# Splitting the Winograd tap matmuls of the first convolution into two row parts per PSUM bank

A Trainium2 kernel in raw Bass, reviewed for correctness before it was run.

## The reference

~~~python
import numpy as np
import jax
import jax.numpy as jnp
def _softmax(x, axis=-1):
    return jax.nn.softmax(x, axis=axis)
def _gelu(x):
    return jax.nn.gelu(x, approximate=True)
def _silu(x):
    return jax.nn.silu(x)
def _sigmoid(x):
    return jax.nn.sigmoid(x)
def _layernorm(x, axis=-1, eps=1e-5):
    m = jnp.mean(x, axis=axis, keepdims=True)
    v = jnp.var(x, axis=axis, keepdims=True)
    return (x - m) / jnp.sqrt(v + eps)
def _scatter_add(tgt, idx, src, axis=0):
    return tgt.at[idx].add(src)
def _segment_sum(src, seg, n):
    return jax.ops.segment_sum(src, seg, n)
kernel_name = 'mk_conv_preact_d2_conv_nchw128_1a9ae1'
def setup_inputs(seed: int = 0):
    np.random.seed(seed)
    _w = jnp.asarray
    def _rec_inputs():
        import jax
        import jax.numpy as jnp
        _gk = jax.random.key(seed)
        x = 7.22e-05 + 1 * jax.random.normal(jax.random.fold_in(_gk, 1), (16, 128, 64, 64), jnp.float32)
        return x
    x = _rec_inputs()
    def _L0_conv_setup():
        import jax, jax.numpy as jnp
        import numpy as np
        INPUT_BITS = 8
        OUT_PREC_BITS = 8
        OUT_RANGE_BITS = 4
        VMAX = 0.6
        CUR_SCALE = 0.01
        CUBIC = 0.1
        KH, KW = (3, 3)
        SH, SW = (1, 1)
        PAD = 1
        WP = 4
        B, CIN, COUT, F, T = (16, 128, 128, 64, 64)
        def dac(x):
            levels = 2.0 ** (INPUT_BITS - 1) - 1.0
            return jnp.round(jnp.clip(x, -1.0, 1.0) * levels) / levels * VMAX
        def adc(y):
            step = 2.0 ** (-OUT_PREC_BITS)
            qmax = 2.0 ** OUT_RANGE_BITS
            return jnp.clip(jnp.round(y * CUR_SCALE / step) * step, -qmax, qmax)
        def unfold2d(v, kh, kw, sh, sw):
            _, _, Tin, Fin = v.shape
            Tp = (Tin - kh) // sh + 1
            Fp = (Fin - kw) // sw + 1
            rows = []
            for i in range(kh):
                cols = []
                for j in range(kw):
                    cols.append(v[:, :, i:i + (Tp - 1) * sh + 1:sh, j:j + (Fp - 1) * sw + 1:sw])
                rows.append(jnp.stack(cols, axis=-1))
            return jnp.stack(rows, axis=-2)
        key = jax.random.key(seed)
        k1, k2, k3, k4 = jax.random.split(key, 4)
        return {'x': jax.random.normal(k1, (B, CIN, F, T), dtype=jnp.float32), 'g_pos': jax.random.uniform(k2, (WP - 1, COUT, CIN, KH, KW), dtype=jnp.float32), 'g_neg': jax.random.uniform(k3, (WP - 1, COUT, CIN, KH, KW), dtype=jnp.float32), 'bias': jax.random.normal(k4, (COUT,), dtype=jnp.float32), 'input_factor': jnp.float32(1.0), 'output_factor': jnp.float32(0.05)}
    _L0_conv_all = _L0_conv_setup()
    _L0_conv_in = {k: v for k, v in _L0_conv_all.items() if k in ('g_pos', 'g_neg', 'bias', 'input_factor', 'output_factor', )}
    del _L0_conv_all
    def _L1_conv_setup():
        import jax, jax.numpy as jnp
        import numpy as np
        BS, C, H, W = (4, 128, 64, 64)
        IC = C // 2
        key = jax.random.key(seed)
        k0, k1, k2, k3, k4, k5 = jax.random.split(key, 6)
        s_in = 1.0 / np.sqrt(C)
        s_ic = 1.0 / np.sqrt(IC)
        return {'x': jax.random.normal(k0, (BS, C, H, W), dtype=jnp.float32), 'Wq': jax.random.normal(k1, (IC, C), dtype=jnp.float32) * s_in, 'Wk': jax.random.normal(k2, (IC, C), dtype=jnp.float32) * s_in, 'Wv': jax.random.normal(k3, (IC, C), dtype=jnp.float32) * s_in, 'B': jax.random.normal(k4, (IC, IC), dtype=jnp.float32) * 0.02, 'Wm': jax.random.normal(k5, (C, IC), dtype=jnp.float32) * s_ic}
    _L1_conv_all = _L1_conv_setup()
    _L1_conv_in = {k: v for k, v in _L1_conv_all.items() if k in ('Wq', 'Wk', 'Wv', 'B', 'Wm', )}
    del _L1_conv_all
    return {
        "x": x,
        "L0_conv_g_pos": _L0_conv_in["g_pos"],
        "L0_conv_g_neg": _L0_conv_in["g_neg"],
        "L0_conv_bias": _L0_conv_in["bias"],
        "L0_conv_input_factor": _L0_conv_in["input_factor"],
        "L0_conv_output_factor": _L0_conv_in["output_factor"],
        "L1_conv_Wq": _L1_conv_in["Wq"],
        "L1_conv_Wk": _L1_conv_in["Wk"],
        "L1_conv_Wv": _L1_conv_in["Wv"],
        "L1_conv_B": _L1_conv_in["B"],
        "L1_conv_Wm": _L1_conv_in["Wm"],
    }
def reference(x, L0_conv_g_pos, L0_conv_g_neg, L0_conv_bias, L0_conv_input_factor, L0_conv_output_factor, L1_conv_Wq, L1_conv_Wk, L1_conv_Wv, L1_conv_B, L1_conv_Wm):
    import jax
    import jax.numpy as jnp
    def _L0_conv_ref(x, g_pos, g_neg, bias, input_factor, output_factor):
        import jax, jax.numpy as jnp
        import numpy as np
        INPUT_BITS = 8
        OUT_PREC_BITS = 8
        OUT_RANGE_BITS = 4
        VMAX = 0.6
        CUR_SCALE = 0.01
        CUBIC = 0.1
        KH, KW = (3, 3)
        SH, SW = (1, 1)
        PAD = 1
        WP = 4
        B, CIN, COUT, F, T = (16, 128, 128, 64, 64)
        def dac(x):
            levels = 2.0 ** (INPUT_BITS - 1) - 1.0
            return jnp.round(jnp.clip(x, -1.0, 1.0) * levels) / levels * VMAX
        def adc(y):
            step = 2.0 ** (-OUT_PREC_BITS)
            qmax = 2.0 ** OUT_RANGE_BITS
            return jnp.clip(jnp.round(y * CUR_SCALE / step) * step, -qmax, qmax)
        def unfold2d(v, kh, kw, sh, sw):
            _, _, Tin, Fin = v.shape
            Tp = (Tin - kh) // sh + 1
            Fp = (Fin - kw) // sw + 1
            rows = []
            for i in range(kh):
                cols = []
                for j in range(kw):
                    cols.append(v[:, :, i:i + (Tp - 1) * sh + 1:sh, j:j + (Fp - 1) * sw + 1:sw])
                rows.append(jnp.stack(cols, axis=-1))
            return jnp.stack(rows, axis=-2)
        v = dac(x * input_factor)
        v = jnp.swapaxes(v, -2, -1)
        v = jnp.pad(v, ((0, 0), (0, 0), (PAD, PAD), (PAD, PAD)))
        patches = unfold2d(v, KH, KW, SH, SW)
        fv = patches + CUBIC * patches ** 3
        g = g_pos - g_neg
        outs = [jnp.einsum('bctfyx,ocyx->btfo', fv, g[i]) for i in range(WP - 1)]
        mem_out = adc(outs[-1])
        for i, bit in enumerate(reversed(range(WP - 1))):
            mem_out = mem_out + adc(outs[i]) * 2.0 ** bit
        mem_out = mem_out * output_factor
        result = mem_out + bias
        return jnp.transpose(result, (0, 3, 2, 1))
    def _L1_conv_ref(x, Wq, Wk, Wv, B, Wm):
        import jax, jax.numpy as jnp
        import numpy as np
        BS, C, H, W = (4, 128, 64, 64)
        IC = C // 2
        bs, c, h, w = x.shape
        xf = x.reshape(bs, c, h * w)
        q = jnp.einsum('jc,bct->bjt', Wq, xf)
        k = jnp.einsum('jc,bct->bjt', Wk, xf)
        v = jnp.einsum('jc,bct->bjt', Wv, xf)
        ek = jnp.exp(k)
        eB = jnp.exp(B)
        num = jnp.einsum('ji,bit->bjt', eB, ek * v)
        den = jnp.einsum('ji,bit->bjt', eB, ek)
        out = q * (num / den)
        out = jnp.einsum('oj,bjt->bot', Wm, out)
        return out.reshape(bs, c, h, w)
    def _gn(v, G=32, eps=1e-5):
        B_, C_, H_, W_ = v.shape
        g = v.reshape(B_, G, C_ // G, H_, W_)
        m = jnp.mean(g, axis=(2, 3, 4), keepdims=True)
        s = jnp.var(g, axis=(2, 3, 4), keepdims=True)
        return ((g - m) / jnp.sqrt(s + eps)).reshape(v.shape)
    def _ln_c(v, eps=1e-6):
        m = jnp.mean(v, axis=1, keepdims=True)
        s = jnp.var(v, axis=1, keepdims=True)
        return (v - m) / jnp.sqrt(s + eps)
    def _ln_t(v, eps=1e-5):
        m = jnp.mean(v, axis=-1, keepdims=True)
        s = jnp.var(v, axis=-1, keepdims=True)
        return (v - m) / jnp.sqrt(s + eps)
    def _to_tokens(v):
        B_, C_, H_, W_ = v.shape
        return v.reshape(B_, C_, H_ * W_).transpose(0, 2, 1)
    def _from_tokens(t, like):
        B_, C_, H_, W_ = like.shape
        return t.transpose(0, 2, 1).reshape(B_, C_, H_, W_)
    x = x + _L0_conv_ref(_gn(x), L0_conv_g_pos, L0_conv_g_neg, L0_conv_bias, L0_conv_input_factor, L0_conv_output_factor)
    x = x + _L1_conv_ref(_gn(x), L1_conv_Wq, L1_conv_Wk, L1_conv_Wv, L1_conv_B, L1_conv_Wm)
    return x
_drawn_inputs = setup_inputs
def setup_inputs(seed=0):
    import zlib
    import numpy as np
    out = dict(_drawn_inputs(seed))
    spreads = {}
    factors = {'L0_conv_g_pos': 7.296, 'L0_conv_g_neg': 7.311, 'L1_conv_B': 8.0}
    for name, (base, spread) in spreads.items():
        noise = np.random.default_rng([zlib.crc32(name.encode()), seed]).standard_normal(out[name].shape)
        drawn = base * np.exp(spread * noise) if base else spread * noise
        out[name] = jnp.asarray(drawn.astype(out[name].dtype))
    for name, factor in factors.items():
        out[name] = (out[name] * factor).astype(out[name].dtype)
    return out
~~~

## The kernel before

This version passed the check below.

Parts that the change does not touch are left out, as marked.

~~~python
from contextlib import ExitStack
import concourse.bass as bass
from concourse import mybir
ALU = mybir.AluOpType
ACT = mybir.ActivationFunctionType
F32 = mybir.dt.float32
F16 = mybir.dt.float16
I16 = mybir.dt.int16
P = 128
B, H, W = 16, 64, 64
NP = 3
IC = 64
GROUP = 4
EPS = 1e-5
ROWS = 16
NG = H // ROWS
PX = ROWS * W
HALF = PX // 2
TP = ROWS // 2
STEPS = NG * NP
LAYER2 = 4
LAST_ORDER = (("keys_values", 0), ("keys_values", 1), ("sums", 0), ("keys_values", 2), ("sums", 1),
              ("keys_values", 3), ("queries", 0), ("sums", 2), ("queries", 1), ("sums", 3), ("queries", 2),
              ("mix", 0), ("queries", 3), ("mix", 1), ("mix", 2), ("mix", 3))
UNSPLIT = 2
LEVELS = 127.0
C = 0.6 / LEVELS
ALPHA = 0.1 * C * C
KAPPA = 1023.0 / (LEVELS + ALPHA * LEVELS ** 3)
WSCALE = 64.0
STEP = 2.0 ** -8
ADC = C * 0.01 / STEP / (KAPPA * WSCALE)
CLIP = 16.0 / STEP
ROUND = 1.5 * 2.0 ** 23
ROOT = (KAPPA * ALPHA) ** 0.5
def conv_layers_kernel(nc, x, g_pos, g_neg, bias, in_factor, out_factor, Wq, Wk, Wv, Bm, Wm, out):
    x_v = x.rearrange("b c h w -> c b (h w)")
    out_v = out.rearrange("b c h w -> c b (h w)")
    gp_v = g_pos.rearrange("i o c y x -> o i (c y x)")
    gn_v = g_neg.rearrange("i o c y x -> o i (c y x)")
    ctx = ExitStack()
    with ctx:
        def sb(name, shape, dt=F32):
            return ctx.enter_context(nc.sbuf_tensor(name, shape, dt))
        def sem(name):
            return ctx.enter_context(nc.semaphore(name))
        xs = [sb(f"xs{i}", [P, H * W]) for i in range(2)]
        x1 = sb("x1", [P, 2, H * W])
        fh = sb("fh", [P, H + 2, W], F16)
        fl = sb("fl", [P, H + 2, W], F16)
        T = [sb(f"T{i}", [P, 2, 4, H // 2, W], F16) for i in range(2)]
        TH = [t[:, 0] for t in T]
        TL = [t[:, 1] for t in T]
        WH = sb("WH", [P, NP, 3, 4, P], F16)
        WL = sb("WL", [P, NP, 3, 4, P], F16)
        lv = [sb(f"lv{i}", [P, PX]) for i in range(2)]
        q16 = [sb(f"q16{i}", [P, PX], I16) for i in range(2)]
        nn = sb("nn", [P, PX], F16)
        m2 = sb("m2", [P, HALF])
        uall = sb("uall", [P, NP, PX], I16)
        u = [uall[:, i, :] for i in range(NP)]
        nn2 = u[0].bitcast(F16)
        zf = sb("zf", [P, HALF])
        last_t = T[0][:, :, :, :, :].rearrange("p a b c d -> p (a b c d)")
        last_f = fh[:, :, :].rearrange("p r w -> p (r w)")
        def work(name, dt, size):
            own = sb(name, [P, size], dt)
            half_words = size * (2 if dt == F32 else 1)
            out = [own[:, :]]
            for k in range(1, NG):
                src, at = (last_f, free_f) if name in ("sa", "sb") else (last_t, free_t)
                piece = src[:, at[0]:at[0] + half_words]
                out.append(piece.bitcast(F32) if dt == F32 else piece)
                at[0] += half_words
            return out
        free_t, free_f = [0], [0]
        zh = work("zh", F16, PX)
        zl = work("zl", F16, PX)
        ek = work("ek", F32, HALF)
        ekv = work("ekv", F32, HALF)
        rec = work("rec", F32, HALF)
        sa = work("sa", F16, HALF)
        sbb = work("sb", F16, HALF)
        wm32 = m2[:, 0:P]
        def two(name, shape):
            return [sb(f"{name}{i}", shape) for i in range(2)]
        st12 = two("st", [P, 2 * NG, 6])
        mv = two("mv", [P, 2])
        gin = two("gin", [P, GROUP + 1])
        gst = two("gst", [P, 6])
        gmv = two("gmv", [P, 2])
        gv = two("gv", [P, 1])
        rs = two("rs", [P, 1])
        sc1 = sb("sc1", [P, 1])
        bi1 = sb("bi1", [P, 1])
        bi2 = sb("bi2", [P, 1])
        wqkv = [sb(f"wqkv{i}", [P, 3 * IC], F16) for i in range(2)]
        eb2 = sb("eb2", [P, P])
        wmh = sb("wmh", [P, P], F16)
        wml = [sb(f"wml{i}", [P, P], F16) for i in range(2)]
        ident = sb("ident", [P, P])
        gsum = sb("gsum", [P, P])
        mask = sb("mask", [P, GROUP])
        mask_made = sem("mask_made")
        mhalf = sb("mhalf", [P, 1])
        bcol = sb("bcol", [P, 1])
        inf = sb("inf", [P, 1])
        outf = sb("outf", [P, 1])
        fin = sb("fin", [P, 1])
        CK = P * 9
        gp = x1[:, 0, 0:NP * CK]
        gn = x1[:, 1, 0:NP * CK]
        halves = T[1][:, 0, 0, :, :].rearrange("p a b -> p (a b)")[:, 0:4 * P].bitcast(F32)
        halves = halves.rearrange("p (k c) -> p k c", k=2)
        wqk_in, wv_in, bm_in, wm_in = (x1[:, 1, NP * CK + n * P:NP * CK + (n + 1) * P] for n in range(4))
        pairs = [ctx.enter_context(nc.psum_tensor(f"pair{i}", [P, 2, HALF], F32)) for i in range(3)]
        L = [ctx.enter_context(nc.psum_tensor(f"L{i}", [P, HALF], F32)) for i in range(2)]
        banks = [[t[:, :] for t in L]] + [[t[:, 0, :], t[:, 1, :]] for t in pairs]
        loaded = [sem(f"loaded{g}") for g in range(NG)]
        stored = [sem(f"stored{g}") for g in range(NG)]
        g_loaded = [sem(f"g_loaded{i}") for i in range(NP)]
        small_loaded = sem("small_loaded")
        factors_loaded = sem("factors_loaded")
        pads_zero = sem("pads_zero")
        consts_made = sem("consts_made")
        factor_scaled = sem("factor_scaled")
        const_step = sem("const_step")
        w_diff0 = sem("w_diff0")
        w_diff = sem("w_diff")
        w_turned = sem("w_turned")
        w_high = sem("w_high")
        w_done = sem("w_done")
        zeroed = sem("zeroed")
        b_exp = sem("b_exp")
        small_turned = sem("small_turned")
        small_high = sem("small_high")
        small_done = sem("small_done")
        mid_ready = sem("mid_ready")
        m2_copied = sem("m2_copied")
        mid_mixed = sem("mid_mixed")
        conv_ready = sem("conv_ready")
        rounded = sem("rounded")
        clipped = sem("clipped")
        clipped_last = sem("clipped_last")
        summed = sem("summed")
        combined = sem("combined")
        biased = sem("biased")
        first_done = sem("first_done")
        leveled = sem("leveled")
        quantised = sem("quantised")
        squared = sem("squared")
        f_ready = sem("f_ready")
        fh_ready = sem("fh_ready")
        fl_ready = sem("fl_ready")
        th_ready = sem("th_ready")
        tl_ready = sem("tl_ready")
        first_rows = sem("first_rows")
        stats_in = [sem("stats_in0"), sem("stats_in1")]
        aggregated = [sem("aggregated0"), sem("aggregated1")]
        spread = [sem("spread0"), sem("spread1")]
        grouped = [sem("grouped0"), sem("grouped1")]
        gstats = [sem("gstats0"), sem("gstats1")]
        gmean = [sem("gmean0"), sem("gmean1")]
        gvar = [sem("gvar0"), sem("gvar1")]
        pool_step = [sem("pool_step0"), sem("pool_step1")]
        scale_made = sem("scale_made")
        scale_ready = sem("scale_ready")
        z_scale = sem("z_scale")
        zf_ready = sem("zf_ready")
        zl_ready = sem("zl_ready")
        zh_ready = sem("zh_ready")
        last_zf = sem("last_zf")
        last_zl = sem("last_zl")
        kv_ready = sem("kv_ready")
        exp_ready = sem("exp_ready")
        ekv_ready = sem("ekv_ready")
        nd_ready = sem("nd_ready")
        rec_ready = sem("rec_ready")
        ratio_ready = sem("ratio_ready")
        q_ready = sem("q_ready")
        o_ready = sem("o_ready")
        o_high = sem("o_high")
        o_low = sem("o_low")
        mix_ready = sem("mix_ready")
        second_done = sem("second_done")
        wm_ready = sem("wm_ready")
        def waits_apart(eng, *waits):
            values = [v if isinstance(v, int) else eng.to_reg(v) for _, v in waits]
            eng.wait_ge(consts_made, 1)
            for (s, _), v in zip(waits, values):
                eng.wait_ge(s, v)
        def turn_bank(n):
            return L[n - 6][:, :] if n in (6, 7) else pairs[min(n, 5) // 2][:, min(n, 5) % 2, :]
        def winograd_rows(eng, f, t, g, which=range(4)):
            d = [f[:, g * ROWS + k:g * ROWS + k + ROWS - 1:2, :] for k in range(4)]
            rows = slice(g * TP, (g + 1) * TP)
            for k in which:
                a, b, op = ((0, 2, ALU.subtract), (1, 2, ALU.add), (2, 1, ALU.subtract), (3, 1, ALU.subtract))[k]
                last = eng.tensor_tensor(t[:, k, rows, :], d[a], d[b], op)
            return last
        block = ctx.enter_context(nc.Block())
        def integers(image, q):
            return nn2 if isinstance(image, int) and image == 0 and q == 1 else nn[:, :]
        def nth(image, per_image, m, back=0):
            return image * per_image + (m + 1 - back * per_image)
        def phases(eng, phase):
            phase(0, 0, (False, False, True, True))
            phase(1, 1, (False, True, True, True))
            with eng.Fori(2, B - 3, 2) as p:
                phase(p, 0, (True, True, True, True))
                phase(p + 1, 1, (True, True, True, True))
            phase(B - 2, 0, (True, True, True, True))
            phase(B - 1, 1, (True, True, True, False))
            phase(B, 0, (True, True, False, False))
        @block.sync
        def _(sp):
            def load(image, parity, g):
                cols = slice(g * PX, (g + 1) * PX)
                sp.dma_start(xs[parity][:, cols].rearrange("p (a n) -> p a n", a=1),
                             x_v[:, bass.ds(image, 1), cols]).then_inc(loaded[g], 16)
            def store(image, parity, k):
                sp.wait_ge(second_done, nth(image, NG, k))
                cols = slice(k * PX, (k + 1) * PX)
                sp.dma_start(out_v[:, bass.ds(image, 1), cols],
                             x1[:, parity, cols].rearrange("p (a n) -> p a n", a=1)
                             ).then_inc(stored[k], 16)
            load(0, 0, 0)
            sp.dma_start(inf[:, :], in_factor.partition_broadcast(P)).then_inc(factors_loaded, 16)
            sp.dma_start(bcol[:, :], bias.rearrange("(c a) -> c a", a=1)).then_inc(factors_loaded, 16)
            sp.dma_start(outf[:, :], out_factor.partition_broadcast(P)).then_inc(factors_loaded, 16)
            for g in range(1, NG):
                load(0, 0, g)
            for i in range(NP):
                sp.dma_start(gp[:, i * CK:(i + 1) * CK], gp_v[:, i, :]).then_inc(g_loaded[i], 16)
                sp.dma_start(gn[:, i * CK:(i + 1) * CK], gn_v[:, i, :]).then_inc(g_loaded[i], 16)
            sp.dma_start(wqk_in[0:IC, :], Wq).then_inc(small_loaded, 16)
            sp.dma_start(wqk_in[IC:P, :], Wk).then_inc(small_loaded, 16)
            sp.dma_start(wv_in[0:IC, :], Wv).then_inc(small_loaded, 16)
            sp.wait_ge(zeroed, 1)
            sp.dma_start(bm_in[0:IC, 0:IC], Bm).then_inc(small_loaded, 16)
            sp.dma_start(bm_in[IC:P, IC:P], Bm).then_inc(small_loaded, 16)
            sp.dma_start(wm_in[:, 0:IC], Wm).then_inc(small_loaded, 16)
            sp.dma_start(wm_in[:, IC:P], Wm).then_inc(small_loaded, 16)
            for g in range(NG - 1):
                sp.wait_ge(stats_in[0], g + 1)
                load(1, 1, g)
            def phase(p, parity, images):
                prev2, prev, cur, nxt = images
                if nxt:
                    if prev:
                        sp.wait_ge(first_done, nth(p - 1, NG, NG - 1))
                    else:
                        sp.wait_ge(stats_in[0], NG)
                    load(p + 1, 1 - parity, NG - 1)
                for g in range(NG):
                    if nxt and g < NG - 1 and not (isinstance(p, int) and p + 2 >= B):
                        sp.wait_ge(first_done, nth(p, NG, g))
                        load(p + 2, parity, g)
                    if prev:
                        store(p - 1, 1 - parity, g)
            phases(sp, phase)
            for k in range(NG):
                sp.wait_ge(stored[k], 16 * B)
        @block.tensor
        def _(pe):
            def turn_plane(i):
                if i:
                    pe.wait_ge(w_diff, i)
                else:
                    pe.wait_ge(w_diff0, 1)
                if i == NP - 1:
                    pe.wait_ge(gvar[0], 1)
                d = gp[:, i * CK:(i + 1) * CK].rearrange("p (c y x) -> p y x c", y=3, x=3)
                one, half, minus = ident[:, :], halves[:, 0, :], halves[:, 1, :]
                for y in range(3):
                    n = i * 3 + y
                    if n == 8:
                        pe.wait_ge(w_done, 6)
                    for j, terms in enumerate((((0, one),), ((0, half), (2, half), (1, half)),
                                               ((0, half), (2, half), (1, minus)), ((2, one),))):
                        for k, (x, eye) in enumerate(terms):
                            last = nc.tensor.matmul(turn_bank(n)[:, j * P:(j + 1) * P], d[:, y, x], eye,
                                                    start=k == 0, stop=k == len(terms) - 1)
                    last.then_inc(w_turned, 1)
            def turn_small():
                pe.wait_ge(small_loaded, 16 * 7)
                pe.wait_ge(w_done, 9)
                nc.tensor.transpose(L[0][:, 0:P], wqk_in, ident[:, :])
                nc.tensor.transpose(L[0][:, P:P + IC], wv_in[0:IC, :], ident[0:IC, 0:IC])
                nc.tensor.transpose(L[1][:, 0:P], bm_in, ident[:, :])
                nc.tensor.transpose(L[1][:, P:2 * P], wm_in, ident[:, :]).then_inc(small_turned, 1)
            def taps(out, plane, parity, g, j, fresh):
                rows = slice(g * TP, (g + 1) * TP)
                out = out.rearrange("p (t w) -> p t w", w=W)
                for y, lo, hi in ((1, 0, W), (0, 1, W), (2, 0, W - 1)):
                    wh, wl = WH[:, plane, y, j, :], WL[:, plane, y, j, :]
                    th, tl = (t[parity][:, j, rows, y - 1 + lo:y - 1 + hi] for t in (TH, TL))
                    to = out[:, :, lo:hi]
                    nc.tensor.matmul(to, wh, th, start=fresh and y == 1, stop=False, skip_group_check=True)
                    nc.tensor.matmul(to, wh, tl, start=False, stop=False, skip_group_check=True)
                    last = nc.tensor.matmul(to, wl, th, start=False, stop=y == 2, skip_group_check=True)
                return last
            def middle(p, parity, n, j, first_image):
                g, i = divmod(n, NP)
                if j == 1:
                    if i == 0 and first_image and g == 0:
                        pe.wait_ge(first_rows, 1)
                    elif i == 0:
                        pe.wait_ge(th_ready, nth(p, NG, g))
                        pe.wait_ge(tl_ready, nth(p, NG, g))
                    if first_image and g == 0:
                        pe.wait_ge(w_done, 3 * (i + 1))
                    else:
                        pe.wait_ge(rounded, nth(p, STEPS, n - 3))
                last = taps(pairs[n % 3][:, j - 1, :], i, parity, g, j, True)
                if j == 2:
                    last.then_inc(mid_ready, 1)
            def outer(p, parity, n, j):
                g, i = divmod(n, NP)
                if j == 0:
                    if isinstance(p, int) and p == 0 and n == 0:
                        pe.wait_ge(th_ready, 1)
                        pe.wait_ge(tl_ready, 1)
                    pe.wait_ge(mid_mixed, nth(p, STEPS, n))
                last = taps(pairs[n % 3][:, j // 3, :], i, parity, g, j, False)
                if j == 3:
                    last.then_inc(conv_ready, 1)
            def group_stats(which, image):
                pe.wait_ge(spread[which], nth(image, 1, 0))
                nc.tensor.matmul(L[which][:, 0:GROUP + 1], gsum[:, :], gin[which][:, :],
                                 start=True, stop=True).then_inc(grouped[which], 1)
            def project(bank, cols, w, parts=range(3)):
                high, low = (t[:, cols * IC:(cols + 1) * IC] for t in wqkv)
                for m in parts:
                    lhsT, rhs = ((high, zh[w]), (low, zh[w]), (high, zl[w]))[m]
                    for h in range(2):
                        last = nc.tensor.matmul(bank[h * IC:(h + 1) * IC, :], lhsT,
                                                rhs[:, h * HALF:(h + 1) * HALF], start=m == 0,
                                                stop=m == 2, skip_group_check=True)
                return last
            def keys_values(image, k, w, nxt):
                pe.wait_ge(zh_ready, nth(image, NG, k))
                if k and not w:
                    pe.wait_ge(second_done, nth(image, NG, k - 1))
                if isinstance(image, int) and image == 0 and k == 0:
                    pe.wait_ge(small_done, 1)
                if k == 0 and nxt:
                    pe.wait_ge(gvar[0], nth(image, 1, 0, -2))
                if w:
                    pe.wait_ge(rounded, STEPS * B)
                project(banks[w][0], 1, w, (0, 1))
                project(banks[w][1], 2, w, (0, 1))
                if isinstance(image, int) and image == B - 1 and k % 2 == 0:
                    pe.wait_ge(last_zl, k // 2 + 1)
                elif isinstance(image, int) and image == B - 1:
                    pe.wait_ge(zl_ready, nth(image, 2 * NG, k))
                else:
                    pe.wait_ge(zl_ready, nth(image, 2 * NG, 2 * k + 1))
                project(banks[w][0], 1, w, (2,))
                project(banks[w][1], 2, w, (2,)).then_inc(kv_ready, 1)
            def numerator_denominator(image, k, w):
                pe.wait_ge(exp_ready, nth(image, NG, k))
                nc.tensor.matmul(banks[w][0], eb2[:, :], ek[w], start=True, stop=True)
                pe.wait_ge(ekv_ready, nth(image, NG, k))
                nc.tensor.matmul(banks[w][1], eb2[:, :], ekv[w], start=True, stop=True).then_inc(nd_ready, 1)
            def queries(image, k, w):
                pe.wait_ge(rec_ready, nth(image, NG, k))
                project(banks[w][0], 0, w).then_inc(q_ready, 1)
            def mix(image, k, w):
                pe.wait_ge(o_low, nth(image, NG, k - UNSPLIT if w else k))
                for h, src in ((0, sa[w]), (1, sbb[w])):
                    out = banks[w][1 - h]
                    nc.tensor.matmul(out, wmh[:, :], src, start=True, stop=False)
                    last = nc.tensor.matmul(out, wml[h][:, :], src, start=False, stop=True)
                last.then_inc(mix_ready, 1)
            def mix_unsplit(image, k, w):
                if k == 0:
                    pe.wait_ge(wm_ready, 2)
                pe.wait_ge(o_ready, nth(image, NG, k))
                for h in range(2):
                    half = slice(h * IC, (h + 1) * IC)
                    last = nc.tensor.matmul(banks[w][1 - h], wm32[half, :], rec[w][half, :], start=True, stop=True)
                last.then_inc(mix_ready, 1)
            def phase(p, parity, images):
                prev2, prev, cur, nxt = images
                first_image = isinstance(p, int) and p == 0
                for n in range(STEPS):
                    k, late = divmod(n - LAYER2, 2)
                    second = prev and cur and n >= LAYER2
                    if n == 0:
                        have, o = prev, (p - 1, 1 - parity, STEPS - 1)
                    else:
                        have, o = cur, (p, parity, n - 1)
                    if cur:
                        middle(p, parity, n, 1, first_image)
                    if prev2 and n == 0:
                        mix(p - 2, NG - 1, 0)
                    if second and not late and k:
                        mix(p - 1, k - 1, 0)
                    if cur:
                        middle(p, parity, n, 2, first_image)
                    if first_image and n == 0:
                        turn_plane(NP - 1)
                    if nxt and n == 3:
                        group_stats(0, p + 1)
                    if second:
                        queries(p - 1, k, 0) if late else keys_values(p - 1, k, 0, nxt)
                    if have:
                        outer(*o, 0)
                    if prev and n == 2:
                        group_stats(1, p - 1)
                    if have:
                        outer(*o, 3)
                    if first_image and n == 1:
                        turn_small()
                    if second and not late:
                        numerator_denominator(p - 1, k, 0)
                if not cur:
                    for stage, k in LAST_ORDER:
                        if stage == "keys_values":
                            keys_values(p - 1, k, k, False)
                        elif stage == "sums":
                            numerator_denominator(p - 1, k, k)
                        elif stage == "queries":
                            queries(p - 1, k, k)
                        elif k < UNSPLIT:
                            mix_unsplit(p - 1, k, k)
                        else:
                            mix(p - 1, k, k)
            pe.wait_ge(consts_made, 1)
            group_stats(0, 0)
            turn_plane(0)
            turn_plane(1)
            phases(pe, phase)
        @block.scalar
        def _(act):
            def high_weights(i):
                for y in range(3):
                    n = 3 * i + y
                    act.wait_ge(w_turned, n + 1)
                    nc.scalar.activation(WH[:, i, y, :, :].rearrange("p j o -> p (j o)"), turn_bank(n),
                                         ACT.Identity, scale=WSCALE).then_inc(w_high, 1)
            def small_weights():
                act.wait_ge(small_turned, 1)
                nc.scalar.activation(wqkv[0][:, :], L[0][:, 0:3 * IC], ACT.Identity, scale=WSCALE)
                nc.scalar.activation(wmh[:, :], L[1][:, P:2 * P], ACT.Identity, scale=WSCALE).then_inc(small_high, 1)
                act.wait_ge(zeroed, 2)
                for h in range(2):
                    d = slice(h * IC, (h + 1) * IC)
                    nc.scalar.activation(eb2[d, d], L[1][d, d], ACT.Exp).then_inc(b_exp, 1)
            def level(image, parity, q):
                if q == 0:
                    act.wait_ge(scale_ready, nth(image, 1, 0))
                b = q % 2
                if not (isinstance(image, int) and image == 0 and q < 2):
                    act.wait_ge(quantised, nth(image, NG, q - 2))
                nc.scalar.activation(q16[b][:, :], xs[parity][:, q * PX:(q + 1) * PX], ACT.Identity,
                                     bias=bi1[:, :], scale=sc1[:, :]).then_inc(leveled, 1)
            def cubic(image, q):
                b = q % 2
                act.wait_ge(quantised, nth(image, NG, q))
                if not (isinstance(image, int) and image == 0 and q < 2):
                    act.wait_ge(fl_ready, nth(image, NG, q - 2))
                    act.wait_ge(fh_ready, nth(image, NG, q - 2))
                nc.scalar.activation(lv[b][:, :], integers(image, q), ACT.Square, scale=ROOT
                                     ).then_inc(squared, 1)
            def copy_m2(p, n, first_image):
                act.wait_ge(mid_ready, nth(p, STEPS, n))
                if not first_image or n >= 1:
                    act.wait_ge(mid_mixed, nth(p, STEPS, n - 1))
                nc.scalar.copy(m2[:, :], pairs[n % 3][:, 1, :]).then_inc(m2_copied, 1)
            def adc_round(p, n, first_image):
                i = n % NP
                act.wait_ge(conv_ready, nth(p, STEPS, n))
                if not first_image or n >= NP:
                    act.wait_ge(first_done, nth(p, NG, n // NP - 1))
                nc.scalar.activation(u[i].rearrange("p (t e w) -> p e t w", e=2, w=W),
                                     pairs[n % 3][:, :, :].rearrange("p e (t w) -> p e t w", w=W),
                                     ACT.Identity, scale=ADC).then_inc(rounded, 1)
            def add_bias(p, parity, g):
                xg = xs[parity][:, g * PX:(g + 1) * PX]
                nc.scalar.activation(xg, xg, ACT.Identity, bias=bcol[:, :]).then_inc(biased, 1)
            def z_high(image, parity, k, w):
                if k == 0:
                    act.wait_ge(z_scale, nth(image, 1, 0))
                if not w:
                    act.wait_ge(q_ready, nth(image, NG, k - 1))
                nc.scalar.activation(zh[w], x1[:, parity, k * PX:(k + 1) * PX], ACT.Identity,
                                     bias=bi2[:, :], scale=rs[1][:, :]).then_inc(zh_ready, 1)
            def exponent(image, k, w):
                act.wait_ge(kv_ready, nth(image, NG, k))
                nc.scalar.activation(ek[w], banks[w][0], ACT.Exp, scale=1.0 / WSCALE).then_inc(exp_ready, 1)
            def gated_high(image, k, w):
                act.wait_ge(o_ready, nth(image, NG, k))
                nc.scalar.copy(sa[w][0:IC, :], rec[w][0:IC, :])
                nc.scalar.copy(sbb[w][IC:P, :], rec[w][IC:P, :]).then_inc(o_high, 1)
            def phase(p, parity, images):
                prev2, prev, cur, nxt = images
                first_image = isinstance(p, int) and p == 0
                for n in range(STEPS):
                    k, late = divmod(n - LAYER2, 2)
                    second = prev and cur and n >= LAYER2
                    if cur:
                        copy_m2(p, n, first_image)
                    if first_image and n == 0:
# ... lines 506 to 522 left out
                    if n == 0 and prev:
                        adc_round(p - 1, STEPS - 1, False)
                    elif n > 0 and n != 7 and cur:
                        adc_round(p, n - 1, first_image)
# ... lines 527 to 548 left out
        def _(dve):
# ... lines 550 to 557 left out
            def small_low():
# ... lines 559 to 564 left out
                for h in range(2):
                    rows = slice(h * IC, (h + 1) * IC)
                    last = nc.vector.scalar_tensor_tensor(out=wml[h][rows, :], in0=L[1][rows, P:2 * P], scalar=WSCALE,
                                                          in1=wmh[rows, :], op0=ALU.mult, op1=ALU.subtract)
                last.then_inc(small_done, 1)
            def channel_stats(which, src, image, g):
                st = st12[which]
                for h in range(2):
                    c = 2 * g + h
                    last = nc.vector.bn_stats(st[:, c, :], src[:, c * HALF:(c + 1) * HALF])
                last.then_inc(stats_in[which], 1)
                if g == NG - 1:
                    waits_apart(dve, (stats_in[which], nth(image, NG, NG - 1)))
# ... lines 578 to 595 left out
            def split_f(image, q):
# ... lines 597 to 602 left out
                if q == 0 and not (isinstance(image, int) and image == 0):
                    dve.wait_ge(th_ready, nth(image, NG, NG - 1, 1))
                    dve.wait_ge(fl_ready, nth(image, NG, NG - 1, 1))
                rows = slice(1 + q * ROWS, 1 + (q + 1) * ROWS)
                nc.vector.tensor_scalar(fh[:, rows, :], lv[b][:, :].rearrange("p (r w) -> p r w", w=W),
                                        ROUND, ROUND, ALU.add, ALU.subtract).then_inc(fh_ready, 1)
            def rows_high(image, parity, g):
# ... lines 610 to 618 left out
            def mix_middle(p, n):
                pair, m = pairs[n % 3], m2
                dve.wait_ge(m2_copied, nth(p, STEPS, n))
                nc.vector.tensor_tensor(pair[:, 1, :], pair[:, 0, :], m[:, :], ALU.subtract)
# ... lines 623 to 630 left out
            def first_residual(p, parity, g):
                cols = slice(g * PX, (g + 1) * PX)
                dve.wait_ge(rounded, nth(p, STEPS, NP * g + 2))
                nc.vector.tensor_scalar(u[2], u[2], CLIP, -CLIP, ALU.min, ALU.max).then_inc(clipped_last, 1)
# ... lines 635 to 667 left out
            def second_residual(image, parity, k, w):
                dve.wait_ge(mix_ready, nth(image, NG, k))
                for h in range(2):
                    xh = x1[:, parity, (2 * k + h) * HALF:(2 * k + h + 1) * HALF]
                    last = nc.vector.scalar_tensor_tensor(out=xh, in0=banks[w][1 - h], scalar=1.0 / WSCALE,
                                                          in1=xh, op0=ALU.mult, op1=ALU.add)
                last.then_inc(second_done, 1)
            def last_z_low(image, parity, k):
                dve.wait_ge(z_scale, nth(image, 1, 0))
# ... lines 677 to 769 left out
            for t in (fh, fl):
                for r in (0, H + 1):
                    last = nc.vector.memset(t[:, r, :], 0.0)
                last.then_inc(pads_zero, 1)
            dve.wait_ge(const_step, 2)
            nc.vector.tensor_reduce(mask[:, :], ident[:, :].rearrange("p (b j) -> p j b", j=GROUP),
# ... lines 776 to 798 left out
        def _(pool):
# ... lines 800 to 849 left out
            def z_low(image, parity, k, w):
                for h in range(2):
# ... lines 852 to 860 left out
                    pool.wait_ge(zh_ready, nth(image, NG, k))
                    cols = slice(h * HALF, (h + 1) * HALF)
                    nc.gpsimd.tensor_tensor(zl[w][:, cols], zf[:, :], zh[w][:, cols], ALU.subtract
                                            ).then_inc(zl_ready, 1)
            def low_part(image, q):
                pool.wait_ge(fh_ready, nth(image, NG, q))
                rows = slice(1 + q * ROWS, 1 + (q + 1) * ROWS)
                if q == 0 and not (isinstance(image, int) and image == 0):
                    pool.wait_ge(tl_ready, nth(image, NG, NG - 1, 1))
                nc.gpsimd.tensor_tensor(fl[:, rows, :], lv[q % 2][:, :].rearrange("p (r w) -> p r w", w=W),
                                        fh[:, rows, :], ALU.subtract).then_inc(fl_ready, 1)
            def phase(p, parity, images):
                prev2, prev, cur, nxt = images
# ... lines 874 to 913 left out
_INS = ["x", "L0_conv_g_pos", "L0_conv_g_neg", "L0_conv_bias", "L0_conv_input_factor", "L0_conv_output_factor",
        "L1_conv_Wq", "L1_conv_Wk", "L1_conv_Wv", "L1_conv_B", "L1_conv_Wm"]
_OUT = ((B, P, H, W), "float32")
def kernel(**inputs):
# ... lines 918 to 920 left out
    from concourse.bass_utils import run_bass_kernel_spmd as _run
    nc = _bacc.Bacc("TRN2", target_bir_lowering=False, num_devices=1)
    arrays, args = {}, []
    for name in _INS:
        a = _np.atleast_1d(_np.ascontiguousarray(inputs[name]))
        arrays[f"in_{name}_dram"] = a
        args.append(nc.dram_tensor(f"in_{name}_dram", a.shape, _mybir.dt.from_np(a.dtype), kind="ExternalInput").ap())
    shape, dtype = _OUT
    args.append(nc.dram_tensor("out_0_dram", shape, _mybir.dt.from_np(_np.dtype(dtype)), kind="ExternalOutput").ap())
# ... lines 930 to 933 left out
~~~

## The change

Each Winograd product for a 16-row group was one 512-column accumulation in a PSUM bank. The change cuts it into two parts of four tile rows (256 columns), and `middle` and `outer` each run all nine matmuls of one part before the other. Only the first matmul of part 0 carries `start`. It opens the bank for both parts, so part 1 overwrites on first touch and then accumulates as before. Semaphores stay on the last matmul of the second part.

~~~diff
--- before.py
+++ after.py
@@ -16,8 +16,9 @@
 NG = H // ROWS
 PX = ROWS * W
 HALF = PX // 2
 TP = ROWS // 2
+PART = TP // 2
 STEPS = NG * NP
 LAYER2 = 4
 LAST_ORDER = (("keys_values", 0), ("keys_values", 1), ("sums", 0), ("keys_values", 2), ("sums", 1),
               ("keys_values", 3), ("queries", 0), ("sums", 2), ("queries", 1), ("sums", 3), ("queries", 2),
@@ -288,16 +289,17 @@
                 nc.tensor.transpose(L[0][:, 0:P], wqk_in, ident[:, :])
                 nc.tensor.transpose(L[0][:, P:P + IC], wv_in[0:IC, :], ident[0:IC, 0:IC])
                 nc.tensor.transpose(L[1][:, 0:P], bm_in, ident[:, :])
                 nc.tensor.transpose(L[1][:, P:2 * P], wm_in, ident[:, :]).then_inc(small_turned, 1)
-            def taps(out, plane, parity, g, j, fresh):
-                rows = slice(g * TP, (g + 1) * TP)
-                out = out.rearrange("p (t w) -> p t w", w=W)
+            def taps(out, plane, parity, g, j, fresh, part):
+                here = slice(part * PART, (part + 1) * PART)
+                rows = slice(g * TP + part * PART, g * TP + (part + 1) * PART)
+                out = out.rearrange("p (t w) -> p t w", w=W)[:, here, :]
                 for y, lo, hi in ((1, 0, W), (0, 1, W), (2, 0, W - 1)):
                     wh, wl = WH[:, plane, y, j, :], WL[:, plane, y, j, :]
                     th, tl = (t[parity][:, j, rows, y - 1 + lo:y - 1 + hi] for t in (TH, TL))
                     to = out[:, :, lo:hi]
-                    nc.tensor.matmul(to, wh, th, start=fresh and y == 1, stop=False, skip_group_check=True)
+                    nc.tensor.matmul(to, wh, th, start=fresh and y == 1 and part == 0, stop=False, skip_group_check=True)
                     nc.tensor.matmul(to, wh, tl, start=False, stop=False, skip_group_check=True)
                     last = nc.tensor.matmul(to, wl, th, start=False, stop=y == 2, skip_group_check=True)
                 return last
             def middle(p, parity, n, j, first_image):
@@ -311,9 +313,10 @@
                     if first_image and g == 0:
                         pe.wait_ge(w_done, 3 * (i + 1))
                     else:
                         pe.wait_ge(rounded, nth(p, STEPS, n - 3))
-                last = taps(pairs[n % 3][:, j - 1, :], i, parity, g, j, True)
+                for part in range(2):
+                    last = taps(pairs[n % 3][:, j - 1, :], i, parity, g, j, True, part)
                 if j == 2:
                     last.then_inc(mid_ready, 1)
             def outer(p, parity, n, j):
                 g, i = divmod(n, NP)
@@ -321,9 +324,10 @@
                     if isinstance(p, int) and p == 0 and n == 0:
                         pe.wait_ge(th_ready, 1)
                         pe.wait_ge(tl_ready, 1)
                     pe.wait_ge(mid_mixed, nth(p, STEPS, n))
-                last = taps(pairs[n % 3][:, j // 3, :], i, parity, g, j, False)
+                for part in range(2):
+                    last = taps(pairs[n % 3][:, j // 3, :], i, parity, g, j, False, part)
                 if j == 3:
                     last.then_inc(conv_ready, 1)
             def group_stats(which, image):
                 pe.wait_ge(spread[which], nth(image, 1, 0))
~~~

## The check

The check is the build for the chip, then a run in the instruction-level simulator with its race detector on. The run must end, and the outputs must be finite and agree with the reference within bounds. The ways it can end:

A. it passes
B. a data race: two accesses to the same memory (SBUF, PSUM or DRAM) that nothing orders, a PSUM bank conflict among them
C. a semaphore race: a wait that different increments can meet, or an increment or clear that is not ordered with a wait and can change what the wait sees
D. deadlock or hang: instructions wait on each other for ever, whether the build finds the cycle, the simulator stops, or the run times out
E. NaN or inf turns up in an output or on the way
F. wrong values: finite, but they differ from the reference by more than the check allows
G. a read of memory that was never written or still holds another tile's data, or an access out of bounds
H. the build refuses the kernel: no space, an operand or instruction that the hardware rules do not allow, or a check of the builder such as low-precision accumulation
I. the chip stops the program with an error

## The review, before the run

**Start flag and written bits (highest risk).** Before, the `y == 1` matmul with `start` covered all 512 columns. Now `start=fresh and y == 1 and part == 0` reaches only columns 0-255. Part 1's first matmul has `start=False` on columns 256-511, which still hold data from step n-3.

It is right only if `start` clears the bits of the whole bank. The Trainium skill's PSUM page says it does: on trn2 the zero region is the full 2 KiB bank over the written quadrants, and a later matmul without the flag overwrites where bits are clear.

Each target `pairs[n % 3][:, j - 1, :]` is `HALF` = 512 fp32 = 2 KiB, exactly one bank. The output spans 128 partitions, so all four quadrants are cleared. Part 1 therefore overwrites in its `wh, th` matmul at `y == 1`, which covers all of 0..W, and accumulates in the next eight.

Setting `start` again for part 1 of `middle` would clear part 0's bits. `outer` would then overwrite the mixed values there. The chosen form avoids that.

**Outer pass.** `fresh` is False, so no `start` is issued. The bits of columns 0-255 and 256-511 were set by the two middle parts. DVE's `mix_middle` writes do not alter bits, so both outer parts add onto the mixed data. `j // 3` gives banks 0 and 1, as before.

**Intervening matmuls.** The two parts run back to back inside `middle`, with nothing between them. Until `outer`, other PE work goes to `L` (`banks[0]`, `group_stats`) or to the other pairs. In image 0, `turn_plane(2)` puts n = 8 in `pairs[2][:, 1]`. Step 2 uses that bank only after `w_done` reaches 9. `LAST_ORDER` reuses the pairs behind `rounded` at `STEPS * B`.

**Indices.** `TP` = 8 and `PART` = 4. For g = 3, part 1, `rows` is 28..32, inside the 32 rows of `T`. `here` is 0..4 or 4..8, so source and destination agree at four rows. Columns: y=1 reads 0..64, y=0 reads 0..63 into 1..64, y=2 reads 1..64 into 0..63. Every shape matches. Together the parts cover the old ranges exactly once.

**Order and counts.** The waits on `th_ready`, `tl_ready`, `first_rows`, `w_done`, `rounded` and `mid_mixed` sit ahead of both parts. `last` is rebound by the loop, so `mid_ready` and `conv_ready` are raised by part 1's final matmul. Matmuls finish in program order, so part 0 is done too. Each semaphore still gets one increment per step, 12 per image. The `nth(p, STEPS, n)` arithmetic holds in every `Fori` trip.

**PSUM readers.** `copy_m2` waits on `mid_ready`, and `mix_middle` waits on `m2_copied`. `adc_round` waits on `conv_ready`. Reuse of a pair waits on `rounded` for n-3. No reader can meet the PE between the parts.

**Uninitialised reads.** `turn_plane` fills all 512 columns of every pair bank before the first tap. Part 1 overwrites in any case.

**Builder.** All tap matmuls keep `skip_group_check=True`. The earlier version already ran `outer` with `start=False` after a `stop`, so part 1 after part 0's `stop` is no new kind of group. N = 256 is legal, and no SBUF or PSUM is added.

**Numerics.** Each output element receives the same products in the same order (y = 1, 0, 2, with three matmuls each). Accuracy is unchanged.

**Other callers.** `taps` is called only in `middle` and `outer`, and both pass `part`. The PE runs twice as many tap matmuls, 72 per step, which is no threat to completion.

**Least trust.** Part 1's first matmul depends on a clear made by another matmul at other columns. A model that cleared only the written columns would give stale sums. The documented bank-wide rule closes this.

Chances: A 92%, B 1%, C 0.5%, D 0.5%, E 1%, F 3%, G 0.5%, H 1%, I 0.5%.

Forecast: A.

## The result

The version passed the check. It also gave the right result on a Trainium2 chip.

## An earlier try

An earlier version of this change gave wrong values:

~~~text
output 0 (16, 128, 64, 64): relative error 5.660e-02 (under 2e-2 is asked for); farthest at (6, 14, 34, 23): -2.5367519855499268 for -1.7395730018615723
~~~

From that version to this one:

~~~diff
--- before.py
+++ after.py
@@ -292,19 +292,19 @@
                 nc.tensor.transpose(L[1][:, P:2 * P], wm_in, ident[:, :]).then_inc(small_turned, 1)
             def taps(out, plane, parity, g, j, fresh, part):
                 here = slice(part * PART, (part + 1) * PART)
                 rows = slice(g * TP + part * PART, g * TP + (part + 1) * PART)
                 out = out.rearrange("p (t w) -> p t w", w=W)[:, here, :]
                 for y, lo, hi in ((1, 0, W), (0, 1, W), (2, 0, W - 1)):
                     wh, wl = WH[:, plane, y, j, :], WL[:, plane, y, j, :]
                     th, tl = (t[parity][:, j, rows, y - 1 + lo:y - 1 + hi] for t in (TH, TL))
                     to = out[:, :, lo:hi]
-                    nc.tensor.matmul(to, wh, th, start=fresh and y == 1, stop=False, skip_group_check=True)
+                    nc.tensor.matmul(to, wh, th, start=fresh and y == 1 and part == 0, stop=False, skip_group_check=True)
                     nc.tensor.matmul(to, wh, tl, start=False, stop=False, skip_group_check=True)
                     last = nc.tensor.matmul(to, wl, th, start=False, stop=y == 2, skip_group_check=True)
                 return last
             def middle(p, parity, n, j, first_image):
                 g, i = divmod(n, NP)
                 if j == 1:
                     if i == 0 and first_image and g == 0:
                         pe.wait_ge(first_rows, 1)
                     elif i == 0:
~~~

## Which parts matter

Each of these was run through the same check:

- the change without its part at lines 299 to 299 (from `nc.tensor.matmul(to, wh, th, start=fresh and y == 1, stop=False, skip_`) of the kernel before: gave wrong values ("output 0 (16, 128, 64, 64): relative error 5.660e-02 (under 2e-2 is asked for); farthest at (6, 14, 34, 23): -2.5367519855499268 for -1.7395730018615723")

## Why

**Part 1 opens without `start`.** The changed line is `start=fresh and y == 1 and part == 0`. In `middle`, part 0's first matmul covers columns 0-255 and carries the flag. Part 1's first matmul covers columns 256-511 and does not, although those columns still hold sums from step n-3, or `turn_plane` data at first use.

It still overwrites them, because the flag clears written bits over the whole 2 KiB bank and not only over the columns written. The Trainium skill's PSUM page gives this zero region for trn2. Each target is one bank: `HALF` is 512 fp32, and three pairs of two plus two `L` tensors make exactly eight banks. The output has 128 partitions, so all four quadrants are cleared.

**Part 0's bits must survive until `outer`.** `outer` calls `taps` with `fresh` False and must add onto the values that `mix_middle` wrote. DVE writes leave the bits alone, so what counts is that the two parts of each middle call together leave all 512 columns marked. Part 0 marks 0-255, part 1 marks 256-511, and no `start` follows in that bank before `outer`.

The other middle call, j = 2, opens the other bank of the pair. The steady-state work between them goes to `L` or to other pairs.

**The slip that breaks it was run.** The earlier try had `start=fresh and y == 1`, so both parts carried the flag. Part 1's flag then cleared the bits of columns 0-255 after part 0 had finished. The data stayed, so `copy_m2` and `mix_middle` still read correct middle products.

When `outer` came to part 0, its first `wh, th` matmul met clear bits and replaced the mixed values. Part 0 kept only the outer products, while part 1 was right. The result was finite and wrong: "relative error 5.660e-02 (under 2e-2 is asked for)".

The reported worst point fits this. Row 34 lies in group 2, which starts at row 32. It is row 2 of the group, so tile row 1, and part 0 holds tile rows 0-3. One point is consistent with the account and does not prove it.

The run without the part at line 299 is the same code as the earlier try and gave the same error at the same point. That one condition therefore decides between right and wrong.

**Semaphores.** `last` leaves the loop `for part in range(2)` bound to part 1's last matmul, and only that one raises `mid_ready` or `conv_ready`. Counts stay at 12 per image, and PE completes matmuls in order, so part 0 is covered. Raising the semaphore inside the loop would double the counts and release readers early (not run).

**No `start` at all.** Without the flag on either part, the middle products would add onto step n-3's sums, whose bits are set (not run).

**Indices.** `rows` and `here` both span four tile rows. For g = 3, part 1, `rows` is 28 to 32, the end of `T`'s 32 rows.

**Not settled.** No run printed the partial sums or the bits, so the overwrite in `outer` is inferred from the code and the documented rule. The size of the error was not derived. Nothing shown tells whether the split makes the kernel faster.

## On a chip

A simulator pass alone would leave open whether the silicon clears the whole bank when the flagged matmul writes only half of it. The Trainium skill's PSUM page records that as measured on trn2, and this version also gave the right result on a Trainium2 chip. Speed on the chip rests on nothing shown.

## The review in hindsight

The forecast was right, and the deciding step was the one ranked first. The review read the bank-wide clear from the PSUM rules and checked that each target is exactly one bank. It concluded that part 1 "overwrites in its `wh, th` matmul at `y == 1`, which covers all of 0..W, and accumulates in the next eight."

It also worked out the opposite choice: "Setting `start` again for part 1 of `middle` would clear part 0's bits. `outer` would then overwrite the mixed values there." The earlier try and the run with that part left out are exactly this case, and both gave wrong values.

Its least-trusted place, part 1's first matmul relying on a clear made at other columns, is the line that those runs single out. It described the danger there as a "model that cleared only the written columns". The danger that was actually met lay on the other side, in a second clear that is too wide, and the review had closed that as well.

## What to carry to other kernels

When one PSUM accumulation is split into column parts of the same bank and a later `start=False` matmul still has to add onto an earlier part, set `start` only on the first matmul issued there, and check that this matmul writes every quadrant that the other parts write. On trn2 the flag clears written bits over the whole bank in the quadrants written, so after a second `start` the next `start=False` matmul on the first part's columns overwrites its sums. Follow the bits to the last accumulating matmul, across any vector-engine rewrite in between, because the harm appears at such a later matmul and not at the second `start`. With `skip_group_check=True`, as on all tap matmuls here, the fault raises no error; here only the comparison with the reference showed it.
